# A change to a kernel

A Trainium2 kernel in raw Bass. Each change is traced through the code before it is run; then its result is given, and at the end why.

## The inputs

From the reference program:

~~~python
kernel_name = 'mk_pixart_seq_d4_seqx_r8_5ee1e1'
~~~

The reference program's inputs, by name, type and shape:

~~~text
x: float32 [16, 128, 128]
cond_1024: float32 [16, 128]
ctx_1024: float32 [16, 77, 128]
mask_BxS2_bf1: bool [16, 77]
mask_SxS_bk0: bool [128, 128]
L0_xcond_W_mod: float32 [128, 768]
L0_xcond_b_mod: float32 [768]
L0_xcond_W_qkv: float32 [128, 384]
L0_xcond_b_qkv: float32 [384]
L0_xcond_W_proj: float32 [128, 128]
L0_xcond_b_proj: float32 [128]
L0_xcond_W_qc: float32 [128, 128]
L0_xcond_b_qc: float32 [128]
L0_xcond_W_kvc: float32 [128, 256]
L0_xcond_b_kvc: float32 [256]
L0_xcond_W_cproj: float32 [128, 128]
L0_xcond_b_cproj: float32 [128]
L0_xcond_W_mlp1: float32 [128, 512]
L0_xcond_b_mlp1: float32 [512]
L0_xcond_W_mlp2: float32 [512, 128]
L0_xcond_b_mlp2: float32 [128]
L1_xcond_adaln_w: float32 [128, 768]
L1_xcond_adaln_b: float32 [768]
L1_xcond_qkv_w: float32 [128, 384]
L1_xcond_qkv_b: float32 [384]
L1_xcond_sa_proj_w: float32 [128, 128]
L1_xcond_sa_proj_b: float32 [128]
L1_xcond_q_w: float32 [128, 128]
L1_xcond_q_b: float32 [128]
L1_xcond_kv_w: float32 [128, 256]
L1_xcond_kv_b: float32 [256]
L1_xcond_ca_proj_w: float32 [128, 128]
L1_xcond_ca_proj_b: float32 [128]
L1_xcond_fc1_w: float32 [128, 512]
L1_xcond_fc1_b: float32 [512]
L1_xcond_fc2_w: float32 [512, 128]
L1_xcond_fc2_b: float32 [128]
L2_xcond_ln1_w: float32 [256, 128]
L2_xcond_ln1_b: float32 [256]
L2_xcond_ln2_w: float32 [256, 128]
L2_xcond_ln2_b: float32 [256]
L2_xcond_ln3_w: float32 [256, 128]
L2_xcond_ln3_b: float32 [256]
L2_xcond_qkv_w: float32 [384, 128]
L2_xcond_sa_out_w: float32 [128, 128]
L2_xcond_q_w: float32 [128, 128]
L2_xcond_k_w: float32 [128, 128]
L2_xcond_v_w: float32 [128, 128]
L2_xcond_ca_out_w: float32 [128, 128]
L2_xcond_ffn_w1: float32 [512, 128]
L2_xcond_ffn_b1: float32 [512]
L2_xcond_ffn_w2: float32 [128, 512]
L2_xcond_ffn_b2: float32 [128]
L3_xcond_adaLN_W: float32 [128, 1152]
L3_xcond_adaLN_b: float32 [1152]
L3_xcond_norm1_w: float32 [128]
L3_xcond_qkv_W: float32 [128, 384]
L3_xcond_attn_out_W: float32 [128, 128]
L3_xcond_normc_w: float32 [128]
L3_xcond_cq_W: float32 [128, 128]
L3_xcond_ck_W: float32 [128, 128]
L3_xcond_cv_W: float32 [128, 128]
L3_xcond_co_W: float32 [128, 128]
L3_xcond_norm2_w: float32 [128]
L3_xcond_mlp_W1: float32 [128, 512]
L3_xcond_mlp_b1: float32 [512]
L3_xcond_mlp_W2: float32 [512, 128]
L3_xcond_mlp_b2: float32 [128]
~~~

## The kernel

This version passes the check below. Parts that the changes do not touch are left out, as marked.

~~~python
from contextlib import ExitStack
import numpy as np
import concourse.bass as bass
from concourse import mybir
ALU = mybir.AluOpType
ACT = mybir.ActivationFunctionType
AX = mybir.AxisListType
F32 = mybir.dt.float32
BF16 = mybir.dt.bfloat16
U8 = mybir.dt.uint8
B, N, D = 16, 128, 128
H, HD = 16, 8
C = 77
FF = 512
NC = FF // D
GB = 2
GROUPS = B // GB
TOK = GB * N
HG = 4
NHG = H // HG
PARTS = 3
STACK = (3, 2, 1)
LOADS = 32 * len(STACK)
VT, VW = 6, 32
ONE_AT = 24
TILE_HEADS = [[0, 1, 2], [3, 4, 5], [6, 7, 8], [9, 10, 11], [12, 13], [14, 15]]
OUT_HEADS = [TILE_HEADS[t][k] for k in range(3) for t in range(4)] + [12, 14, 13, 15]
SCALE = float(HD) ** -0.5
BIG = 3.3895313892515355e38
SELF, CROSS, MLP = range(3)
def phase(kind, layer, **more):
    p = dict(kind=kind, layer=layer, mod=None, gate=None, bias=None, qk=None, rope=None, mask=False, eps=0,
             gelu=None)
    p.update(more)
    return p
PHASES = [
# ... lines 37 to 49 left out
NMOD, NGATE, NBIAS, NLAYER, NROPE = 10, 7, 8, 4, 3
NEXT = dict(unit=0, att=0, mlp=0, rope=0, gated=0, cross=0)
for p_ in PHASES:
    p_.update({k + "0": v for k, v in NEXT.items()})
    NEXT["unit"] += GROUPS
    NEXT["att"] += GROUPS * (p_["kind"] != MLP)
    NEXT["mlp"] += GROUPS * (p_["kind"] == MLP)
    NEXT["rope"] += GROUPS * (p_["rope"] is not None)
    NEXT["gated"] += GROUPS * (p_["gate"] is not None)
    NEXT["cross"] += GROUPS * (p_["kind"] == CROSS)
class Unit:
    def __init__(self, p, i, parity):
        self.p, self.i, self.par = p, i, parity
        self.kind, self.layer = p["kind"], p["layer"]
        self.T = N if self.kind == SELF else C
        self.attends = self.kind != MLP
    def n(self, sort="unit"):
        return self.p[sort + "0"] + self.i
    def seq(self, b=0):
        return GB * self.i + b
def static(n):
    if 0 <= n < GROUPS * len(PHASES):
        return Unit(PHASES[n // GROUPS], n % GROUPS, n % 2)
    return None
def alone(unit, n):
    unit(*[static(m) for m in (n - 1, n, n + 1, n + 2)])
def run(eng, unit):
    for k, p in enumerate(PHASES):
        first = GROUPS * k
        alone(unit, first)
        alone(unit, first + 1)
        with eng.Fori(1, GROUPS // 2 - 1) as pair:
            for odd in range(2):
                unit(*[Unit(p, pair * 2 + (odd + m), (odd + m) % 2) for m in (-1, 0, 1, 2)])
        alone(unit, first + GROUPS - 2)
        alone(unit, first + GROUPS - 1)
    alone(unit, GROUPS * len(PHASES))
VC = VT * VW
WQ, WK, WV, WO, CQ, CK, CV, CO, W1, W2, WEND = np.cumsum([0, D, D, VC, D, D, D, VC, D, FF, FF]).tolist()
def build(nc, x, cond_t, ctx_tok, ctx_t, w, wrot, modw, modb, gatew, gateb, normw, colb, rowb, rowv, mlpb,
          smask, cmask, cmask_t, ident, identb, jmask4, sel, ropec, ropes, out):
    with ExitStack() as ctx:
        def sb(name, shape, dt=F32):
            return ctx.enter_context(nc.sbuf_tensor(name, shape, dt))
        X = sb("X", [N, B, D])
        W = sb("W", [D, NLAYER, WEND])
        WR = sb("WR", [D, NROPE, 2, D])
        SCL = sb("SCL", [D, NMOD, B])
        SHF = sb("SHF", [D, NMOD, B])
        CTXT = sb("CTXT", [D, B * C])
        CTXN = sb("CTXN", [D, B * C])
        COLB = sb("COLB", [D, 8])
        ROWB = sb("ROWB", [N, NBIAS, D])
        ROWV = sb("ROWV", [N, 8, VC])
        MLPB = sb("MLPB", [D, NLAYER, NC])
        ID = sb("ID", [N, N])
        IDB = sb("IDB", [N, N], BF16)
        J4 = sb("J4", [N, HG])
        SEL = sb("SEL", [N, GB * NHG, N], BF16)
        RC = sb("RC", [D, NROPE, 2 * TOK])
        RS = sb("RS", [D, NROPE, 2 * TOK])
        SM = sb("SM", [N, N], BF16)
        CM = sb("CM", [N, B, C], BF16)
        CMT = sb("CMT", [C, B])
        ONE = sb("ONE", [N, N], BF16)
        NHALF = sb("NHALF", [N, GB])
        EPS = sb("EPS", [N, 2, GB])
        XN = sb("XN", [N, GB, D])
        ST = sb("STAT", [N, GB, 6])
        HOLD = sb("HOLD", [N, 1])
        HELD = sb("HELD", [N, 1])
        MV = sb("MV", [N, GB, 2])
        VE = sb("VE", [N, GB])
        RSTD = sb("RSTD", [N, GB])
        XNT = sb("XNT", [D, 2, TOK])
        GATE = sb("GATE", [N, 2, GB, D])
        CG = sb("CG", [D, 2, GB * C])
        CMG = sb("CMG", [N, 2, GB, C], BF16)
        CMTG = sb("CMTG", [C, 2, GB])
        WORK = sb("WORK", [D, 4, 2 * TOK])
        QKT, T1, T2, R1 = [WORK[:, k, :] for k in range(4)]
        PT = sb("PT", [D, PARTS, 2 * TOK], BF16)
        QH = sb("QH", [N, 2, H, TOK], BF16)
        KH = sb("KH", [N, 2, H * TOK], BF16)
        VX = sb("VX", [N, 2, GB, VC])
        VXC = sb("VXC", [N, 2, GB, VC])
        MX = sb("MX", [N, GB * H])
        MHL = sb("MHL", [N, 2, N // 2], BF16)
        MBD = sb("MBD", [N, 2, HG, N], BF16)
        PR = sb("PR", [N, GB, H * N])
        HT = sb("HT", [D, 2, NC, TOK])
        OSA = sb("OSA", [N, GB, 3 * N])
        OSB = sb("OSB", [N // 2, GB, 2 * N])
        RDEN = sb("RDEN", [N, H])
        OQ = sb("OQ", [N, GB, D])
        OT = sb("OT", [D, GB, N])
        YT = sb("YT", [N, 2, GB, D])
        CRAW = PR[:, 0, :].rearrange("p (b d) -> p b d", b=B)
        MODW = PR[:, 1, :]
        GATEW = HT[:, :, :, :].rearrange("p u c t -> p (u c t)")[:, 0:NGATE * D]
        G = WORK[0:B, :, :].rearrange("p a t -> p (a t)")[:, 0:2 * NGATE * D].rearrange("p (a c) -> p a c", a=2)
        CS = sb("CS", [D, 2, B])
        CT = sb("CT", [D, 3, B])
        MODB = sb("MODB", [D, 2 * NMOD])
        NORMW = sb("NORMW", [D, 3])
        MU8 = sb("MU8", [N, N + B], U8)
        CM8 = sb("CM8", [1, B * C], U8)
        gate_dram = nc.dram_tensor("gate_rows", (B, NGATE * D), F32, kind="Internal").ap()
        q_dram = nc.dram_tensor("q_parts", (2, PARTS, D, TOK), BF16, kind="Internal").ap()
        ks_dram = nc.dram_tensor("k_parts", (2, PARTS, D, TOK), BF16, kind="Internal").ap()
        kc_dram = nc.dram_tensor("k_context_parts", (2, PARTS, D, GB * C), BF16, kind="Internal").ap()
        SC = ctx.enter_context(nc.psum_tensor("SC", [N, 4, 512], F32))
        POA = ctx.enter_context(nc.psum_tensor("POA", [N, 512], F32))
        POB = ctx.enter_context(nc.psum_tensor("POB", [N, 512], F32))
        TP = ctx.enter_context(nc.psum_tensor("TP", [N, 2, 512], F32))
        TR, PY = TP[:, 0, :], TP[:, 1, :]
        PYOT = PY[:, 2 * D:3 * D]
        PYM = PY[:, 3 * D:3 * D + N // 2].bitcast(BF16)
# ... lines 168 to 173 left out
        names = ("cond_in mods_in gatew_in small_in ctx_in ctxt_in const_in wrot_in gate_out gate_in out_done "
                 "silu_exp silu_step cond_ready mod_psum mod_step mods_ready g_psum g_ready mask_ready const_set "
                 "wq_scaled cstats cmoments cvar crstd cn_ready ct_psum ct_ready "
                 "ln_stats ln_moments var_eps rstd_ready xn_ready xnt_psum xnt_ready cg_ready cm_ready "
                 "qk_psum v_psum rope_parts qkt_ready part1 rest1 part2 part3 parts_out qk_in v_ready "
                 "s_psum mx_ready neg_hi neg_ready m_psum mbd_ready st_psum p_ready o_psum oa_ready ob_ready "
                 "tr_psum rden_ready oq_ready ot_psum ot_ready y_psum yt_ready gated x_ready h_psum h_ready").split()
        S = {k: ctx.enter_context(nc.semaphore("s_" + k)) for k in names}
        x_in = [ctx.enter_context(nc.semaphore(f"s_x_in{i}")) for i in range(4)]
        w_in = [ctx.enter_context(nc.semaphore(f"s_w_in{i}")) for i in range(NLAYER)]
        block = ctx.enter_context(nc.Block())
        NCONST, NSMALL = 6, 9
        def wait(eng, name, value):
            if not isinstance(value, int) or value > 0:
                eng.wait_ge(S[name], value)
        def wl(layer, at, width=D):
            return W[:, layer, at:at + width]
        def weights(u):
            return (WQ, WK, WV, WO) if u.kind == SELF else (CQ, CK, CV, CO)
        def width(u):
            return TOK + GB * u.T
        def k_dram(u):
            return ks_dram if u.kind == SELF else kc_dram
        @block.sync
        def _(sp):
# ... lines 199 to 209 left out
            def ahead(*values):
                return [v if isinstance(v, int) else sp.to_reg(v) for v in values]
            def stack(u):
                a = u.n("att")
                loaded, split, left, used = ahead(LOADS * a, a + 1, 32 * (a + 1), 4 * (a - 1))
                wait(sp, "qk_in", loaded)
# ... lines 216 to 229 left out
            def gates(u):
                if u.p["gate"] is not None:
                    used, last = ahead(u.n() - 1, 16 * u.n("gated"))
                    wait(sp, "x_ready", used)
                    wait(sp, "gate_in", last)
                    at = u.p["gate"] * D
                    sp.dma_start(GATE[:, u.par, :, :],
                                 gate_dram[bass.ds(u.seq(), GB), at:at + D].partition_broadcast(N))\
                      .then_inc(S["gate_in"], 16)
            def unit(prev, u, nxt, nxt2):
                if nxt:
                    gates(nxt)
                if prev and prev.p is PHASES[-1]:
                    wait(sp, "x_ready", *ahead(prev.n() + 1))
                    sp.dma_start(out[bass.ds(prev.seq(), GB)].rearrange("b t d -> t b d"),
                                 X[:, bass.ds(prev.seq(), GB), :]).then_inc(S["out_done"], 16)
                if nxt2 and nxt2.attends:
                    stack(nxt2)
            alone(unit, -2)
            for layer in range(1, NLAYER):
# ... lines 250 to 256 left out
        def _(act):
# ... lines 258 to 279 left out
            with act.Fori(0, GROUPS) as i:
                act.wait_ge(S["ct_psum"], i + 1)
                act.activation(CTXN[:, bass.ds(GB * C * i, GB * C)], TR[:, 0:GB * C], ACT.Copy)\
                   .then_inc(S["ct_ready"], 1)
            def normed(u):
                wait(act, "xnt_psum", u.n() + 1)
                m = u.p["mod"]
                if m is None:
                    act.activation(XNT[:, u.par, :], TR[:, 0:TOK], ACT.Copy).then_inc(S["xnt_ready"], GB)
                    return
                for b in range(GB):
                    s = bass.ds(u.seq(b), 1)
                    act.activation(XNT[:, u.par, b * N:b * N + N], TR[:, b * N:b * N + N], ACT.Identity,
                                   bias=SHF[:, m, s], scale=SCL[:, m, s]).then_inc(S["xnt_ready"], 1)
            def qk(u):
                a, end = u.n("att"), width(u)
                if u.p["rope"] is None:
                    wait(act, "rest1", a)
                    wait(act, "qk_psum", a + 1)
                    if u.p["qk"] is None:
                        act.activation(QKT[:, 0:end], POB[:, 0:end], ACT.Copy).then_inc(S["qkt_ready"], 2)
                    else:
                        for k, (lo, hi) in enumerate(((0, TOK), (TOK, end))):
                            c = u.p["qk"] + k
                            act.activation(QKT[:, lo:hi], POB[:, lo:hi], ACT.Identity, bias=COLB[:, c:c + 1])\
                               .then_inc(S["qkt_ready"], 1)
                wait(act, "parts_out", 32 * a)
                wait(act, "qkt_ready", 2 * (a + 1))
                act.activation(PT[:, 0, 0:end], QKT[:, 0:end], ACT.Copy).then_inc(S["part1"], 1)
            def second_part(u):
                a, end = u.n("att"), width(u)
                wait(act, "rest1", a + 1)
                act.activation(PT[:, 1, 0:end], R1[:, 0:end], ACT.Copy).then_inc(S["part2"], 1)
            def transposed(u, b):
                wait(act, "ot_psum", 2 * u.n("att") + b + 1)
                act.activation(OT[:, b, :], PYOT, ACT.Copy).then_inc(S["ot_ready"], 1)
            def probabilities(u, k):
                b, pr = divmod(k, 2)
                more = {}
                if u.p["mask"] and u.kind == CROSS:
                    more = dict(bias=CMTG[:, u.par, b:b + 1])
                wait(act, "st_psum", 4 * u.n("att") + k + 1)
                act.activation(PR[0:u.T, b, pr * 1024:pr * 1024 + 1024], SC[0:u.T, 2:4, :],
                               ACT.Exp, **more).then_inc(S["p_ready"], 1)
            def outputs(u, b):
                wait(act, "o_psum", 2 * u.n("att") + b + 1)
                act.activation(OSA[:, b, :], POA[:, 0:3 * N], ACT.Copy).then_inc(S["oa_ready"], 1)
            def hidden(u):
                f = ACT.Gelu if u.p["gelu"] == "erf" else ACT.Gelu_apprx_tanh
                for c in range(NC):
                    wait(act, "h_psum", NC * u.n("mlp") + c + 1)
                    act.activation(HT[:, u.par, c, :], SC[:, c, 0:TOK], f,
                                   bias=MLPB[:, u.layer, c:c + 1]).then_inc(S["h_ready"], 1)
            def unit(prev, u, nxt, nxt2):
                late = prev and prev.attends
                now = u and u.attends
                ahead = nxt2 and nxt2.attends
                if now:
                    if u.p["mask"] and u.kind == CROSS:
                        wait(act, "cm_ready", 2 * (u.i + 1))
                    probabilities(u, 0)
                if late:
                    transposed(prev, 1)
                if now:
                    probabilities(u, 1)
                if nxt2:
                    normed(nxt2)
                if ahead:
                    qk(nxt2)
                if now:
                    probabilities(u, 2)
                if ahead:
                    second_part(nxt2)
                if now:
                    outputs(u, 0)
                    probabilities(u, 3)
                    transposed(u, 0)
                    outputs(u, 1)
                if nxt and not nxt.attends:
                    hidden(nxt)
            act.wait_ge(S["mods_ready"], 1)
            act.wait_ge(S["const_in"], 16 * NCONST)
            act.wait_ge(S["mask_ready"], 7)
            act.wait_ge(S["gate_out"], 16)
            alone(unit, -2)
            alone(unit, -1)
            run(act, unit)
        @block.gpsimd
        def _(pool):
            def hold():
                pool.tensor_tensor(HELD[:, :], NHALF[:, 0:1], NHALF[:, 0:1], ALU.mult)
            pool.memset(NHALF[:, :], -0.5).then_inc(S["const_set"], 1)
            pool.memset(EPS[:, 0, :], 1e-6).then_inc(S["const_set"], 1)
            pool.memset(EPS[:, 1, :], 1e-5).then_inc(S["const_set"], 1)
            pool.memset(ONE[:, :], 0.0).then_inc(S["const_set"], 1)
            pool.memset(CM[:, :, :], 0.0).then_inc(S["const_set"], 1)
            pool.wait_ge(S["const_set"], 5)
            pool.memset(ONE[0:1, :], 1.0).then_inc(S["const_set"], 1)
            pool.wait_ge(w_in[0], 16)
            for at in (WQ, CQ):
                pool.tensor_scalar(wl(0, at), wl(0, at), SCALE, None, ALU.mult).then_inc(S["wq_scaled"], 1)
            pool.memset(QH[:, :, :, :], 0.0).then_inc(S["const_set"], 1)
            pool.memset(KH[:, :, :], 0.0).then_inc(S["const_set"], 1)
            pool.memset(VXC[:, :, :, :], 0.0).then_inc(S["const_set"], 1)
            pool.memset(MHL[:, :, :], 0.0).then_inc(S["const_set"], 1)
            with pool.Fori(0, GROUPS) as i:
                pool.wait_ge(S["cmoments"], i + 1)
                pool.tensor_tensor(VE[0:C, :], MV[0:C, :, 1], EPS[0:C, 0, :], ALU.add).then_inc(S["cvar"], 1)
                pool.wait_ge(S["cvar"], i + 1)
                pool.tensor_tensor(RSTD[0:C, :], VE[0:C, :], NHALF[0:C, :], ALU.pow).then_inc(S["crstd"], 1)
            def moments(u):
                n = u.n()
                wait(pool, "ln_moments", n + 1)
                pool.tensor_tensor(VE[:, :], MV[:, :, 1], EPS[:, u.p["eps"], :], ALU.add).then_inc(S["var_eps"], 1)
                wait(pool, "var_eps", n + 1)
                pool.tensor_tensor(RSTD[:, :], VE[:, :], NHALF[:, :], ALU.pow).then_inc(S["rstd_ready"], 1)
                if u.kind == CROSS:
                    src = CTXN if u.layer == 0 else CTXT
                    pool.tensor_copy(CG[:, u.par, :], src[:, bass.ds(C * u.seq(), GB * C)]).then_inc(S["cg_ready"], 1)
            def third_part(u):
                a, end = u.n("att"), width(u)
                wait(pool, "part2", a + 1)
                pool.tensor_tensor(PT[:, 2, 0:end], R1[:, 0:end], PT[:, 1, 0:end], ALU.subtract)\
                    .then_inc(S["part3"], 1)
            def masks(u):
                wait(pool, "p_ready", 4 * (u.n("att") - 1))
                hold()
                pool.tensor_copy(CMG[:, u.par, :, :], CM[:, bass.ds(u.seq(), GB), :]).then_inc(S["cm_ready"], 1)
                pool.tensor_copy(CMTG[:, u.par, :], CMT[:, bass.ds(u.seq(), GB)]).then_inc(S["cm_ready"], 1)
            def add(u):
                mine = bass.ds(u.seq(), GB)
                wait(pool, "yt_ready", u.n() + 1)
                if u.p["gate"] is not None:
                    wait(pool, "gate_in", 16 * (u.n("gated") + 1))
                    pool.tensor_tensor(YT[:, u.par, :, :], YT[:, u.par, :, :], GATE[:, u.par, :, :], ALU.mult)\
                        .then_inc(S["gated"], 1)
                    wait(pool, "gated", u.n("gated") + 1)
                pool.tensor_tensor(X[:, mine, :], X[:, mine, :], YT[:, u.par, :, :], ALU.add).then_inc(S["x_ready"], 1)
            def unit(prev, u, nxt, nxt2):
                if nxt and nxt.kind == CROSS and nxt.p["mask"]:
                    masks(nxt)
                if nxt2:
                    moments(nxt2)
                if prev:
                    add(prev)
                if nxt2 and nxt2.attends:
                    third_part(nxt2)
            alone(unit, -2)
            alone(unit, -1)
# ... lines 429 to 442 left out
        def _(dve):
# ... lines 444 to 489 left out
            def stats(u):
                n = u.n()
                if u.p is not PHASES[0]:
                    dve.wait_ge(S["x_ready"], n - GROUPS + 1)
                for b in range(GB):
                    ins = dve.bn_stats(ST[:, b, :], X[:, bass.ds(u.seq(b), 1), :])
                ins.then_inc(S["ln_stats"], 1)
                wait(dve, "ln_stats", n + 1)
                dve.tensor_copy(HOLD[:, :], ST[:, 0, 0:1])
                for b in range(GB):
                    ins = dve.bn_aggr(MV[:, b, :], ST[:, b, :])
                ins.then_inc(S["ln_moments"], 1)
            def normalise(u):
                n = u.n()
                wait(dve, "rstd_ready", n + 1)
                wait(dve, "xnt_psum", n)
                for b in range(GB):
                    ins = dve.tensor_scalar(XN[:, b, :], X[:, bass.ds(u.seq(b), 1), :], MV[:, b, 0:1],
                                            RSTD[:, b:b + 1], ALU.subtract, ALU.mult)
                ins.then_inc(S["xn_ready"], 1)
            def residual(u):
                n = u.n()
                wait(dve, "y_psum", n + 1)
                wait(dve, "x_ready", n - 1)
                y = PY[:, 0:GB * D].rearrange("p (b d) -> p b d", b=GB)
                if u.p["bias"] is None:
                    dve.tensor_copy(YT[:, u.par, :, :], y).then_inc(S["yt_ready"], 1)
                else:
                    row = ROWB[:, u.p["bias"]:u.p["bias"] + 1, :].to_broadcast([N, GB, D])
                    dve.tensor_tensor(YT[:, u.par, :, :], y, row, ALU.add).then_inc(S["yt_ready"], 1)
            def v_tiles(u):
                a = u.n("att")
                wait(dve, "v_psum", a + 1)
                dst = VX if u.kind == SELF else VXC
                k = u.p["att0"] // GROUPS
                dve.tensor_tensor(dst[0:u.T, u.par, :, :], POA[0:u.T, 0:GB * VC].rearrange("p (b c) -> p b c", b=GB),
                                  ROWV[0:u.T, k:k + 1, :].to_broadcast([u.T, GB, VC]), ALU.add)\
                   .then_inc(S["v_ready"], 1)
            def rotated(u):
                a, end = u.n("att"), width(u)
                if u.p["rope"] is not None:
                    r = u.p["rope"]
                    wait(dve, "qk_psum", a + 1)
                    dve.tensor_tensor(T1[:, 0:end], POB[:, 0:end], RC[:, r, 0:end], ALU.mult)\
                       .then_inc(S["rope_parts"], 1)
                    dve.tensor_tensor(T2[:, 0:end], TR[:, 0:end], RS[:, r, 0:end], ALU.mult)\
                       .then_inc(S["rope_parts"], 1)
                    wait(dve, "rope_parts", 2 * (u.n("rope") + 1))
                    dve.tensor_tensor(QKT[:, 0:end], T1[:, 0:end], T2[:, 0:end], ALU.add)\
                       .then_inc(S["qkt_ready"], 2)
                wait(dve, "part1", a + 1)
                wait(dve, "part3", a)
                dve.tensor_tensor(R1[:, 0:end], QKT[:, 0:end], PT[:, 0, 0:end], ALU.subtract)\
                   .then_inc(S["rest1"], 1)
            def maxima(u, k):
                wait(dve, "s_psum", 4 * u.n("att") + k + 1)
                bank = SC[:, 0:2, 0:HG * u.T].rearrange("p g (h k) -> p g h k", h=HG)
                dve.tensor_reduce(MX[:, 8 * k:8 * k + 8].rearrange("p (g h) -> p g h", g=2), bank, AX.X, ALU.max)\
                   .then_inc(S["mx_ready"], 1)
            def divide(u, b):
                k = 2 * u.n("att") + b
                wait(dve, "tr_psum", k + 1)
                dve.reciprocal(RDEN[:, :], sums).then_inc(S["rden_ready"], 1)
                wait(dve, "rden_ready", k + 1)
                dve.tensor_tensor(OQ[:, b, 0:96].rearrange("p (i t d) -> p i t d", i=3, t=4), own_a,
                                  RDEN[:, 0:12].rearrange("p (i t) -> p i t", i=3).unsqueeze(3)
                                  .to_broadcast([N, 3, 4, HD]), ALU.mult)
                dve.tensor_tensor(OQ[:, b, 96:128].rearrange("p (i t d) -> p i t d", i=2, t=2), own_b,
                                  RDEN[:, 12:16].rearrange("p (i t) -> p i t", i=2).unsqueeze(3)
                                  .to_broadcast([N, 2, 2, HD]), ALU.mult).then_inc(S["oq_ready"], 1)
            def outputs(u, b):
                wait(dve, "o_psum", 2 * u.n("att") + b + 1)
                dve.tensor_copy(OSB[:, b, :], POB[0:N // 2, 0:2 * N]).then_inc(S["ob_ready"], 1)
            def negated(u):
                a = u.n("att")
                wait(dve, "mx_ready", 4 * (a + 1))
                dve.tensor_scalar(MHL[:, 0, 0:GB * H], MX[:, :], -1.0, None, ALU.mult).then_inc(S["neg_hi"], 1)
                wait(dve, "neg_hi", a + 1)
                dve.scalar_tensor_tensor(out=MHL[:, 1, 0:GB * H], in0=MX[:, :], scalar=-1.0, in1=MHL[:, 0, 0:GB * H],
                                         op0=ALU.mult, op1=ALU.subtract).then_inc(S["neg_ready"], 1)
            def spread(u):
                a = u.n("att")
                wait(dve, "m_psum", a + 1)
                dve.tensor_tensor(MBD[:, u.par, :, :], PYM.unsqueeze(1).to_broadcast([N, HG, N]),
                                  J4[:, :].unsqueeze(2).to_broadcast([N, HG, N]), ALU.mult).then_inc(S["mbd_ready"], 1)
            def unit(prev, u, nxt, nxt2):
                late = prev and prev.attends
                now = u and u.attends
                soon = nxt and nxt.attends
                ahead = nxt2 and nxt2.attends
                if soon:
                    v_tiles(nxt)
                if nxt2:
                    stats(nxt2)
                if late:
                    divide(prev, 1)
                if nxt2:
                    normalise(nxt2)
                if prev:
                    residual(prev)
                if soon:
                    maxima(nxt, 0)
                if ahead:
                    rotated(nxt2)
                if soon:
                    maxima(nxt, 1)
                if now:
                    outputs(u, 0)
                if soon:
                    maxima(nxt, 2)
                if now:
                    divide(u, 0)
                if soon:
                    maxima(nxt, 3)
                    negated(nxt)
                if now:
                    outputs(u, 1)
                if soon:
                    spread(nxt)
            dve.wait_ge(S["const_in"], 16 * NCONST)
            dve.wait_ge(S["const_set"], 10)
            for k in range(4):
                dve.wait_ge(x_in[k], 16)
            dve.wait_ge(S["gate_out"], 16)
            alone(unit, -2)
            alone(unit, -1)
            run(dve, unit)
        @block.tensor
        def _(pe):
            def mm(o, l, r, start=True, stop=True, **more):
                return pe.matmul(o, l, r, start=start, stop=stop, **more)
            pe.wait_ge(S["cond_ready"], 1)
            for part in range(2):
                pe.wait_ge(S["mods_in"], 16 * (part + 1))
                for k in range(NMOD):
                    at = part * 256 + k * B
                    last = mm(PY[:, at:at + B], MODW[:, k * D:k * D + D], CS[:, 0 if k < 4 else 1, :])
                last.then_inc(S["mod_psum"], 1)
                pe.wait_ge(S["mod_step"], part + 1)
            pe.wait_ge(S["gatew_in"], 32)
            mm(SC[0:B, 0, 0:4 * D], CS[:, 0, :], GATEW[:, 0:4 * D]).then_inc(S["g_psum"], 1)
            mm(SC[0:B, 1, 0:3 * D], CS[:, 1, :], GATEW[:, 4 * D:7 * D]).then_inc(S["g_psum"], 1)
            pe.wait_ge(S["const_in"], 16 * NCONST)
            with pe.Fori(0, GROUPS) as i:
                pe.wait_ge(S["cn_ready"], i + 1)
                pe.wait_ge(S["ct_ready"], i)
                for b in range(GB):
                    last = pe.transpose(TR[:, b * C:b * C + C], XN[0:C, b, :], ID[0:C, 0:C])
                last.then_inc(S["ct_psum"], 1)
            pe.wait_ge(S["ct_ready"], GROUPS)
            pe.wait_ge(S["g_ready"], 2)
            pe.wait_ge(S["const_set"], 10)
            def normed(u):
                wait(pe, "xnt_ready", GB * u.n())
                wait(pe, "xn_ready", u.n() + 1)
                for b in range(GB):
                    last = pe.transpose(TR[:, b * N:b * N + N], XN[:, b, :], ID[:, :])
                last.then_inc(S["xnt_psum"], 1)
            def source(u):
                return XNT[:, u.par, :] if u.kind == SELF else CG[:, u.par, :]
            def project_v(u):
                wait(pe, "oa_ready", 2 * (u.n("att") - 1))
                for b in range(GB):
                    last = mm(POA[0:u.T, b * VC:b * VC + VC], source(u)[:, b * u.T:b * u.T + u.T],
                              wl(u.layer, weights(u)[2], VC))
                last.then_inc(S["v_psum"], 1)
            def project_qk(u):
                wq, wk = [wl(u.layer, k) for k in weights(u)[:2]]
                x, src, end = XNT[:, u.par, :], source(u)[:, 0:GB * u.T], width(u)
                wait(pe, "xnt_ready", GB * (u.n() + 1))
                if u.kind == CROSS:
                    wait(pe, "cg_ready", u.n("cross") + 1)
                wait(pe, "ob_ready", 2 * (u.n("att") - 2))
                if isinstance(u.i, int) and u.i == 0:
                    layer = u.layer
                    pe.wait_ge(w_in[layer], 16)
                    pe.wait_ge(S["wq_scaled"], 2 * layer + 2 if layer < 2 else 2 * NLAYER + NROPE)
                last = mm(POB[:, 0:TOK], wq, x)
                last = mm(POB[:, TOK:end], wk, src)
                if u.p["rope"] is not None:
                    mm(TR[:, 0:TOK], WR[:, u.p["rope"], 0, :], x)
                    last = mm(TR[:, TOK:end], WR[:, u.p["rope"], 1, :], src)
                last.then_inc(S["qk_psum"], 1)
            def keys(u, h, b):
                k = KH[:, u.par, 0:H * GB * u.T].rearrange("p (h t) -> p h t", h=H)
                return k[:, h, b * u.T:b * u.T + u.T]
            def scores(u, k):
                b, a = k // 2, u.n("att")
                if k == 0:
                    wait(pe, "qk_in", LOADS * (a + 1))
                    if u.p["mask"] and u.kind == CROSS:
                        wait(pe, "cm_ready", 2 * (u.i + 1))
                wait(pe, "mx_ready", 4 * a + k)
                masked = u.p["mask"]
                for bank in range(2):
                    g = 2 * (k % 2) + bank
                    whole = SC[:, bank, 0:HG * u.T].rearrange("p (h k) -> p h k", h=HG)
                    if masked and u.kind == SELF:
                        mm(whole, IDB[:, :], SM[:, :].unsqueeze(1).to_broadcast([N, HG, N]), stop=False,
                           skip_group_check=True)
                    elif masked:
                        mm(whole, ONE[:, :], CMG[:, u.par, b:b + 1, :].to_broadcast([N, HG, C]), stop=False,
                           skip_group_check=True)
                    for j in range(HG):
                        last = mm(whole[:, j, :], QH[:, u.par, HG * g + j, b * N:b * N + N], keys(u, HG * g + j, b),
                                  start=not masked, skip_group_check=masked)
                last.then_inc(S["s_psum"], 1)
            def shifted(u, k):
                b, pr = divmod(k, 2)
                a = u.n("att")
                wait(pe, "p_ready", 4 * a + k)
                masked = u.p["mask"] and u.kind == SELF
                for bank in range(2):
                    g = 2 * pr + bank
                    dst = SC[0:u.T, 2 + bank, :].rearrange("p (h q) -> p h q", h=HG)
                    if masked:
                        mm(dst, SM[:, :], IDB[:, :].unsqueeze(1).to_broadcast([N, HG, N]), stop=False,
                           skip_group_check=True)
                    else:
                        mm(dst, SEL[:, NHG * b + g, 0:u.T], MBD[:, u.par, :, :], stop=False, skip_group_check=True)
                    for j in range(HG):
                        last = mm(dst[:, j, :], keys(u, HG * g + j, b), QH[:, u.par, HG * g + j, b * N:b * N + N],
                                  start=False, stop=not masked, skip_group_check=True)
                    if masked:
                        last = mm(dst, SEL[:, NHG * b + g, 0:u.T], MBD[:, u.par, :, :], start=False, skip_group_check=True)
                last.then_inc(S["st_psum"], 1)
            def values(u, b):
                wait(pe, "p_ready", 4 * u.n("att") + 2 * b + 2)
                v = (VX if u.kind == SELF else VXC)[:, u.par, b, :]
                for t, heads in enumerate(TILE_HEADS):
                    bank, row = (POA, t) if t < 4 else (POB, t - 4)
                    n = len(heads) * N
                    last = mm(bank[VW * row:VW * row + VW, 0:n], v[:, VW * t:VW * t + VW],
                              PR[:, b, heads[0] * N:heads[0] * N + n])
                last.then_inc(S["o_psum"], 1)
            def to_rows(u, b):
                k = 2 * u.n("att") + b
                wait(pe, "oa_ready", k + 1)
                wait(pe, "ob_ready", k + 1)
                for i in range(3):
                    pe.transpose(TR[:, i * N:i * N + N], OSA[:, b, i * N:i * N + N], ID[:, :])
                for i in range(2):
                    at = 3 * N + i * N // 2
                    last = pe.transpose(TR[:, at:at + N // 2], OSB[:, b, i * N:i * N + N], ID[0:N // 2, 0:N // 2])
                last.then_inc(S["tr_psum"], 1)
            def to_features(u, b):
                wait(pe, "oq_ready", 2 * u.n("att") + b + 1)
                pe.transpose(PYOT, OQ[:, b, :], ID[:, :]).then_inc(S["ot_psum"], 1)
            def project_out(u, b):
                wait(pe, "ot_ready", 2 * u.n("att") + b + 1)
                last = mm(PY[:, b * D:b * D + D], OT[:, b, :], wl(u.layer, weights(u)[3]))
                if b == GB - 1:
                    last.then_inc(S["y_psum"], 1)
            def hidden(u, chunks):
                for c in chunks:
                    wait(pe, "h_ready", NC * (u.n("mlp") - 1) + c + 1)
                    mm(SC[:, c, 0:TOK], wl(u.layer, W1 + c * D), XNT[:, u.par, :]).then_inc(S["h_psum"], 1)
            def mlp_out(u):
                wait(pe, "h_ready", NC * (u.n("mlp") + 1))
                wait(pe, "yt_ready", u.n())
                for b in range(GB):
                    for c in range(NC):
                        last = mm(PY[:, b * D:b * D + D], HT[:, u.par, c, b * N:b * N + N], wl(u.layer, W2 + c * D),
                                  start=c == 0, stop=c == NC - 1)
                last.then_inc(S["y_psum"], 1)
            def unit(prev, u, nxt, nxt2):
                late = prev and prev.attends
                now = u and u.attends
                soon = nxt and nxt.attends
                ahead = nxt2 and nxt2.attends
                if now:
                    wait(pe, "mbd_ready", u.n("att") + 1)
                    shifted(u, 0)
                if late:
                    to_rows(prev, 1)
                if now:
                    shifted(u, 1)
                if late:
                    to_features(prev, 1)
                if nxt and not soon and not now:
                    wait(pe, "xnt_ready", GB * (nxt.n() + 1))
                    hidden(nxt, range(NC))
                if late:
                    project_out(prev, 1)
                if u and not now:
                    mlp_out(u)
                if nxt2:
                    normed(nxt2)
                if soon:
                    scores(nxt, 0)
                if ahead:
                    project_qk(nxt2)
                if now:
                    shifted(u, 2)
                if soon:
                    scores(nxt, 1)
                if now:
                    if soon:
                        wait(pe, "v_ready", nxt.n("att") + 1)
                    if ahead:
                        wait(pe, "qkt_ready", 2 * (nxt2.n("att") + 1))
                    values(u, 0)
                    shifted(u, 3)
                if soon:
                    scores(nxt, 2)
                if now:
                    wait(pe, "xnt_ready", GB * (u.n() + 3))
                    to_rows(u, 0)
                if soon:
                    scores(nxt, 3)
                if now:
                    values(u, 1)
                    wait(pe, "yt_ready", u.n())
                    to_features(u, 0)
                    project_out(u, 0)
                if soon:
                    wait(pe, "neg_ready", nxt.n("att") + 1)
                    pe.transpose(PYM, MHL[:, :, :].rearrange("p a c -> p (a c)"), IDB[:, :]).then_inc(S["m_psum"], 1)
                if ahead:
                    project_v(nxt2)
                if nxt and not soon and now:
                    hidden(nxt, range(NC))
            alone(unit, -2)
            alone(unit, -1)
            run(pe, unit)
def kernel(**inputs):
    import ml_dtypes
    import concourse.bacc as bacc
    from concourse.bass_utils import run_bass_kernel_spmd
    t = {k: np.asarray(v) for k, v in inputs.items()}
    L = [{k[9:]: v for k, v in t.items() if k.startswith(f"L{n}_xcond_")} for n in range(4)]
    a, b, c, d = L
    def cut(m, n):
        return m[..., n * D:(n + 1) * D]
    by_width = np.arange(D).reshape(H, HD).T.reshape(-1)
    swap = np.arange(D).reshape(H, 2, HD // 2)[:, ::-1].reshape(-1)[by_width]
    outs = np.concatenate([np.arange(h * HD, h * HD + HD) for h in OUT_HEADS])
    def tiles(m, one=0.0):
        r = np.zeros(m.shape[:-1] + (VT, VW), m.dtype)
        for k, heads in enumerate(TILE_HEADS):
            r[..., k, 0:HD * len(heads)] = m[..., heads[0] * HD:(heads[-1] + 1) * HD]
        r[..., ONE_AT] = one
        return r.reshape(m.shape[:-1] + (VC,))
    def blocks(wt):
        return np.concatenate([wt[k * D:k * D + D] for k in range(NC)], axis=1)
    def layer(q, k, v, o, cq, ck, cv, co, w1, w2):
        return np.concatenate([q[:, by_width], k[:, by_width], tiles(v), o[outs], cq[:, by_width], ck[:, by_width],
                               tiles(cv), co[outs], w1, blocks(w2)], axis=1)
    qkv2 = c["qkv_w"].T
    w = np.stack([
        layer(*[cut(a["W_qkv"], n) for n in range(3)], a["W_proj"], a["W_qc"], cut(a["W_kvc"], 0), cut(a["W_kvc"], 1),
              a["W_cproj"], a["W_mlp1"], a["W_mlp2"]),
        layer(*[cut(b["qkv_w"], n) for n in range(3)], b["sa_proj_w"], b["q_w"], cut(b["kv_w"], 0), cut(b["kv_w"], 1),
              b["ca_proj_w"], b["fc1_w"], b["fc2_w"]),
        layer(*[cut(qkv2, n) for n in range(3)], c["sa_out_w"].T, c["q_w"].T, c["k_w"].T, c["v_w"].T,
              c["ca_out_w"].T, c["ffn_w1"].T, c["ffn_w2"].T),
        layer(*[cut(d["qkv_W"], n) for n in range(3)], d["attn_out_W"], d["cq_W"], d["ck_W"], d["cv_W"],
              d["co_W"], d["mlp_W1"], d["mlp_W2"]),
    ])
    wrot = np.stack([m[:, swap] for m in (cut(qkv2, 0), cut(qkv2, 1), c["q_w"].T, c["k_w"].T, cut(d["qkv_W"], 0),
                                          cut(d["qkv_W"], 1))], axis=1).reshape(D, NROPE, 2, D)
    lns = [(c[f"ln{k}_w"].T, c[f"ln{k}_b"]) for k in (1, 2, 3)]
    scale = [(a["W_mod"], a["b_mod"], 1), (a["W_mod"], a["b_mod"], 4), (b["adaln_w"], b["adaln_b"], 1),
             (b["adaln_w"], b["adaln_b"], 4)] + [(x, y, 0) for x, y in lns] + \
            [(d["adaLN_W"], d["adaLN_b"], k) for k in (1, 4, 7)]
    shift = [(a["W_mod"], a["b_mod"], 0), (a["W_mod"], a["b_mod"], 3), (b["adaln_w"], b["adaln_b"], 0),
             (b["adaln_w"], b["adaln_b"], 3)] + [(x, y, 1) for x, y in lns] + \
            [(d["adaLN_W"], d["adaLN_b"], k) for k in (0, 3, 6)]
    gate = [(a["W_mod"], a["b_mod"], 2), (a["W_mod"], a["b_mod"], 5), (b["adaln_w"], b["adaln_b"], 2),
            (b["adaln_w"], b["adaln_b"], 5)] + [(d["adaLN_W"], d["adaLN_b"], k) for k in (2, 5, 8)]
    modw = np.concatenate([cut(x, n) for x, _, n in scale + shift], axis=1)
    modb = np.stack([cut(y, n) for _, y, n in scale + shift], axis=1)
    gatew = np.concatenate([cut(x, n) for x, _, n in gate], axis=1)
    gateb = np.concatenate([cut(y, n) for _, y, n in gate])
    colb = np.stack([m[by_width] for m in (cut(a["b_qkv"], 0), cut(a["b_qkv"], 1), a["b_qc"], cut(a["b_kvc"], 0),
                                           cut(b["qkv_b"], 0), cut(b["qkv_b"], 1), b["q_b"], cut(b["kv_b"], 0))],
# ... lines 866 to 868 left out
    rowv = np.stack([tiles(m, 1.0) for m in (cut(a["b_qkv"], 2), cut(a["b_kvc"], 1), cut(b["qkv_b"], 2),
                                             cut(b["kv_b"], 1))] + [tiles(np.zeros(D, np.float32), 1.0)] * 4)
    mlpb = np.stack([x.reshape(NC, D).T for x in (a["b_mlp1"], b["fc1_b"], c["ffn_b1"], d["mlp_b1"])], axis=1)
    row = np.arange(N)
    jmask4 = (row[:, None] % HG == np.arange(HG)).astype(np.float32)
# ... lines 874 to 880 left out
    pos[0] = np.tile(tok, 2 * GB)
    pos[1, :TOK] = np.tile(tok, GB)
    pos[1, TOK:TOK + GB * C] = np.tile(np.arange(C), GB)
    pos[2] = np.tile(tok % (N // 2), 2 * GB)
# ... lines 885 to 897 left out
    args = {k[3:]: nc.dram_tensor(k, v.shape, mybir.dt.from_np(v.dtype), kind="ExternalInput").ap()
            for k, v in arrays.items()}
    out = nc.dram_tensor("out", (B, N, D), F32, kind="ExternalOutput").ap()
# ... lines 901 to 904 left out
~~~

## The check

Each version is built for the chip and then run in the instruction-level simulator with its race detector on. The run must end, and the outputs must be finite and agree with the reference within bounds. A version can fail by a data race, a semaphore race, a deadlock, NaN or inf, wrong values, a read of memory that it has not written, or a refusal by the build. The simulator fills memory that was never written with NaN and refuses most reads of bytes that still belong to an earlier tile.

## Change 1, to the kernel above

~~~diff
--- before.py
+++ after.py
@@ -339,21 +339,23 @@
                         wait(act, "cm_ready", 2 * (u.i + 1))
                     probabilities(u, 0)
                 if late:
+                    transposed(prev, 0)
+                if now:
+                    probabilities(u, 1)
+                if late:
                     transposed(prev, 1)
-                if now:
-                    probabilities(u, 1)
                 if nxt2:
                     normed(nxt2)
+                if now:
+                    probabilities(u, 2)
                 if ahead:
                     qk(nxt2)
                 if now:
-                    probabilities(u, 2)
+                    probabilities(u, 3)
                 if ahead:
                     second_part(nxt2)
                 if now:
                     outputs(u, 0)
-                    probabilities(u, 3)
-                    transposed(u, 0)
                     outputs(u, 1)
                 if nxt and not nxt.attends:
                     hidden(nxt)
@@ -579,26 +581,26 @@
                 ahead = nxt2 and nxt2.attends
                 if soon:
                     v_tiles(nxt)
+                if late:
+                    divide(prev, 0)
                 if nxt2:
                     stats(nxt2)
+                if soon:
+                    maxima(nxt, 0)
                 if late:
                     divide(prev, 1)
                 if nxt2:
                     normalise(nxt2)
+                if soon:
+                    maxima(nxt, 1)
                 if prev:
                     residual(prev)
                 if soon:
-                    maxima(nxt, 0)
+                    maxima(nxt, 2)
                 if ahead:
                     rotated(nxt2)
-                if soon:
-                    maxima(nxt, 1)
                 if now:
                     outputs(u, 0)
-                if soon:
-                    maxima(nxt, 2)
-                if now:
-                    divide(u, 0)
                 if soon:
                     maxima(nxt, 3)
                     negated(nxt)
@@ -757,51 +759,56 @@
                 now = u and u.attends
                 soon = nxt and nxt.attends
                 ahead = nxt2 and nxt2.attends
+                if late:
+                    wait(pe, "qkt_ready", 2 * (prev.n("att") + 1))
+                    to_rows(prev, 0)
                 if now:
                     wait(pe, "mbd_ready", u.n("att") + 1)
                     shifted(u, 0)
+                if soon:
+                    if u and not now:
+                        wait(pe, "h_ready", NC * (u.n("mlp") + 1))
+                    scores(nxt, 0)
+                if late:
+                    wait(pe, "yt_ready", prev.n())
+                    to_features(prev, 0)
+                if now:
+                    shifted(u, 1)
                 if late:
                     to_rows(prev, 1)
-                if now:
-                    shifted(u, 1)
-                if late:
-                    to_features(prev, 1)
                 if nxt and not soon and not now:
                     wait(pe, "xnt_ready", GB * (nxt.n() + 1))
                     hidden(nxt, range(NC))
+                if soon:
+                    scores(nxt, 1)
+                if late:
+                    project_out(prev, 0)
+                    to_features(prev, 1)
+                if nxt2:
+                    normed(nxt2)
+                if now:
+                    shifted(u, 2)
                 if late:
                     project_out(prev, 1)
                 if u and not now:
                     mlp_out(u)
-                if nxt2:
-                    normed(nxt2)
-                if soon:
-                    scores(nxt, 0)
                 if ahead:
                     project_qk(nxt2)
-                if now:
-                    shifted(u, 2)
-                if soon:
-                    scores(nxt, 1)
-                if now:
+                if soon:
+                    scores(nxt, 2)
+                if now:
+                    shifted(u, 3)
                     if soon:
                         wait(pe, "v_ready", nxt.n("att") + 1)
                     if ahead:
                         wait(pe, "qkt_ready", 2 * (nxt2.n("att") + 1))
                     values(u, 0)
-                    shifted(u, 3)
-                if soon:
-                    scores(nxt, 2)
-                if now:
-                    wait(pe, "xnt_ready", GB * (u.n() + 3))
-                    to_rows(u, 0)
                 if soon:
                     scores(nxt, 3)
                 if now:
+                    wait(pe, "oa_ready", 2 * u.n("att") + 1)
+                    wait(pe, "ob_ready", 2 * u.n("att") + 1)
                     values(u, 1)
-                    wait(pe, "yt_ready", u.n())
-                    to_features(u, 0)
-                    project_out(u, 0)
                 if soon:
                     wait(pe, "neg_ready", nxt.n("att") + 1)
                     pe.transpose(PYM, MHL[:, :, :].rearrange("p a c -> p (a c)"), IDB[:, :]).then_inc(S["m_psum"], 1)
~~~

### Trace

1. The diff, hunk by hunk.
 - ACT `unit`: `transposed(prev, 0)` replaces `transposed(u, 0)`, one unit later. `probabilities` 1 to 3 move earlier relative to `normed`, `qk` and `second_part`. Touches PY, OT, SC banks 2-3, TR.
 - DVE `unit`: `divide(prev, 0)` replaces `divide(u, 0)`; the four `maxima` are spread differently. Touches TR, RDEN, OQ, MX, SC banks 0-1.
 - PE `unit`: `to_rows`, `to_features` and `project_out` of half 0 move to the next unit. `scores` and `shifted` are reordered. Waits removed: `xnt_ready` at `GB * (u.n() + 3)` and `yt_ready` at `u.n()`. Waits added: `qkt_ready`, `yt_ready` at `prev.n()`, `h_ready`, and `oa_ready`/`ob_ready` before `values(u, 1)`.

Call the unit number t: prev=t-1, u=t, nxt=t+1, nxt2=t+2. Take a middle trip inside an attention phase, where u has attention index a.

2. TR (TP bank 0) with the moved `to_rows(prev, 0)`. Its earlier writer in unit t-1 is `normed(t+1)`, read by ACT, and possibly the rope matmuls of `project_qk(t+1)`, read by DVE. The added wait `qkt_ready, 2 * (prev.n("att") + 1)` names prev, not t+1. Does it protect anything? It is already met. Protection comes from elsewhere: PE in unit t-1 executed `wait(pe, "qkt_ready", 2 * (nxt2.n("att") + 1))`, whose nxt2 is t+1, before `values(u, 0)`. That count follows both rope reads, because QKT is formed after `rope_parts`.

3. The same bank when t+1 is an MLP unit: `ahead` was false in t-1, so no `qkt_ready` wait ran, and the old `xnt_ready` wait is gone. ACT in t-1 runs `normed(nxt2)` before `probabilities(u, 2)` and `(u, 3)`. PE `values(u, 1)` waits `p_ready` 4a'+4, a' being the index of t-1, given by the later ACT instruction. The Trainium skill's PSUM page calls the ScalarE and VectorE queues strict FIFO, so that ACT read is over. `to_rows` also waits `oa_ready`, later still on ACT.

4. TR inside the unit. `to_rows(prev, 1)` follows `to_features(prev, 0)`, which waits `oq_ready` for half 0, so `divide(prev, 0)` has read TR. `normed(nxt2)` follows `to_features(prev, 1)`, which waits for half 1. `project_qk` then waits `xnt_ready` for nxt2 before its rope writes. TR has no open pair.

5. With `late` false (u the last MLP unit before a rope SELF phase), can `normed(nxt2)` overwrite TR while `rotated(nxt)` reads it? `normed` waits `xn_ready` n+1, given by `normalise(nxt2)`, which DVE runs after the preceding unit's `rotated`. Closed.

6. PY bank. `to_features(prev, 0)` needs `residual(t-2)` finished: `wait(pe, "yt_ready", prev.n())` states exactly that. It also needs `spread(u)` finished reading PYM: when u attends, `mbd_ready` was awaited earlier in the unit; when u is MLP, no spread exists. `project_out(prev, 0)` waits `ot_ready` 1 beyond the base, so ACT is off the bank. `to_features(prev, 1)` comes next, and `project_out(prev, 1)` waits the second `ot_ready`. The PE work between these goes to SC or TR.

7. PYM without the old `yt_ready` wait: PE transposes into PY at the unit's end while DVE may be reading PY in `residual(prev)`? PE first waits `neg_ready` for nxt. DVE order is `residual(prev)`, `maxima(nxt, 2)`, ..., `negated(nxt)`; the final `negated` instruction gives that count and in turn waits on `mx_ready` and `neg_hi`. The read is therefore over. For an MLP u, `mlp_out` waits `yt_ready` at `u.n()`.

8. PSUM flags in PY. The transpose of half 1 clears bits after half 0's projected data was written. The skill says clearing affects bits, not data; each `project_out` is a single matmul with start true, and `mlp_out` runs each four-matmul group without interruption. Both halves survive.

9. SC. `scores(nxt, 0)` now precedes `mlp_out` when u is MLP; ACT could still be reading hidden chunks in banks 0-1. The new `wait(pe, "h_ready", NC * (u.n("mlp") + 1))` covers all four chunks. With nxt MLP and u attending, `hidden(nxt)` comes after `values(u, 1)`, whose `p_ready` 4a+4 ends the reads of banks 2-3; `mbd_ready` ended the maxima reads of 0-1. Its XNT input was covered by the removed wait; `normed(nxt2)` waits `xnt_ready` at `GB * nxt2.n()`, equal to `GB * (nxt.n() + 1)`. Covered, as nxt2 exists there.

10. POA and POB. `values(u, 0)` waits `v_ready` for nxt and `qkt_ready` for nxt2, and `to_rows(prev, 1)` already awaited the previous outputs. `values(u, 1)` overwrites both banks: ACT and DVE must have evacuated half 0. The added `oa_ready` and `ob_ready` at 2a+1 say so, replacing those that were inside `to_rows(u, 0)`. `project_qk(nxt2)` waits `ob_ready` for everything through prev.

11. SBUF reuse. OSA and OSB half 0 are rewritten by outputs after `o_psum` of the next unit, behind `to_rows(prev, 0)` on PE. OQ is rewritten after a later `tr_psum`; OT after a later `ot_psum`, behind the old `project_out`. RDEN: `divide(prev, 1)` writes it after the half 0 multiplies on the same FIFO, and `tr_psum` for half 1 itself needed `oq_ready` of half 0.

12. Deadlock, PE followed in order. `scores(t+1, 0)` needs loads from SP unit t-1, whose `gates(t)` waits `x_ready` t-1, hence `add(t-2)`; its residual and projection lie in unit t-1. The body of `stack` is partly left out; its printed value `4 * (a - 1)` counts att units through that two back, complete in t-1.
 `to_features(prev, 0)` needs `divide(prev, 0)`, behind `v_tiles` only, fed by t-1. `scores(nxt, 1)` needs `maxima(nxt, 0)`, ahead of `divide(prev, 1)`. `project_out(prev, 0)` needs ACT `transposed(prev, 0)`, behind `probabilities(u, 0)`, whose `shifted` was issued. `to_features(prev, 1)` needs `divide(prev, 1)`, after `maxima(nxt, 0)`: available. `normed` needs `normalise`, next on DVE, with Pool `moments` fed by `stats`.

13. Remaining cycle check. `shifted(u, 2)` needs `probabilities(u, 1)`, after `transposed(prev, 0)`. `project_qk` needs ACT `normed`, after `transposed(prev, 1)`. `scores(nxt, 2)` needs `maxima(nxt, 1)`. `shifted(u, 3)` needs `probabilities(u, 2)`, now before `qk`. The `qkt_ready` wait for a rope unit needs `rotated`, behind `residual(prev)` (y_psum already issued) and `maxima(nxt, 2)` (scores 2 already issued). `oa_ready` needs `second_part`, fed by `rest1`; `ob_ready` needs `outputs(u, 0)`, placed before `maxima(nxt, 3)`. `neg_ready` needs scores 3, issued. No cycle appears.

14. Ends. At t=-1, u is None, so `u and not now` is falsy and `scores(0, 0)` uses loads from t=-2. At t=0 prev is None. PHASES is left out, but the last unit's tail still runs in the extra `alone` call. At a CROSS phase, `masks(nxt)` waits `p_ready` of units already finished by PE and ACT, so no added dependency arises.

15. Weighing: the riskiest access is the PYM transpose after losing `yt_ready`, closed by `wait(pe, "neg_ready", nxt.n("att") + 1)` with `residual(prev)` ahead of `negated` on DVE. Next is `to_rows(prev, 0)` on TR, closed by `p_ready` and the preceding unit's `qkt_ready`. No printed line gives a race, cycle or changed value; the forecast is a pass, with residual risk in the omitted SP lines.

Verdict before the run: it passes the check (chance of passing: 88 in 100).

### Result

The version passed the check.

## Why change 1 passed

A near version failed with a data race:

~~~text
PsumBankConflict: PSUM bank conflict (core 0): PE WRITE(SC) and the earlier Activation READ(SC) both use PSUM bank 0, partitions 0-31, and nothing orders them: the earlier instruction is Activation instruction #295 and engine PE is only synchronized with Activation instructions through #294.
Prior Instruction I-1955 : ACT Activation wait:S[s_h_psum]>=29 out=[dt.float32@HT_set+1024:[[2048, 128], [1, 256]]] in=[dt.float32@SC_set:[[2048, 128], [1, 256]], dt.float32@MLPB_set:[[16, 128], [1, 1]], 1, 0] func=ActivationFunctionType.Gelu_apprx_tanh  update:S[s_h_ready]++1
[cut]
~~~

From that version to this one:

~~~diff
--- before.py
+++ after.py
@@ -767,4 +767,6 @@
                     shifted(u, 0)
                 if soon:
+                    if u and not now:
+                        wait(pe, "h_ready", NC * (u.n("mlp") + 1))
                     scores(nxt, 0)
                 if late:
~~~

The change moves `scores(nxt, 0)` ahead of `mlp_out(u)`. Where u is the last MLP unit and nxt attends, PE then writes SC banks 0-1, which `hidden(u)` filled and ACT may still be reading through Gelu. In the kernel before the change, `mlp_out(u)` stood first and its `wait(pe, "h_ready", NC * (u.n("mlp") + 1))` covered this. The changed version repeats that wait before the scores.

The near version lacks only those two lines. Its message names a PE write to SC bank 0 and Activation #295, a Gelu read waiting `s_h_psum>=29`. By the code 29 = 4·7 + 0 + 1, which is chunk 0 of MLP unit 7. PE's own waits in `hidden` for that unit reach only h_ready 4·6 + 4 = 28, the last chunk of unit 6. Between that chunk and #295 ACT still runs `normed`, `qk` and `second_part` for the attention unit that comes next, so #294 is likely its `second_part`. The added wait asks for 4·8 = 32, so all four reads are over.

The deciding rule is in the message and in the Trainium skill's PSUM page: two engines may not use one bank and quadrant at once. That page gives `PSUM_COLLISION` for a TensorE write against a ScalarE read, so the near version's fault is a real hazard; it was not run on a chip.

The other moved accesses keep waits: `neg_ready` before PYM, `oa_ready` and `ob_ready` before `values(u, 1)`.

The trace in hindsight. The forecast was right. Step 9 decided it: it asked whether ACT could still be reading hidden chunks in banks 0-1 and closed that with the new `h_ready` wait, the very line the near version lacks. Recounted against the code, one clause is false, without effect on the verdict: step 1 has `probabilities` 1 to 3 move earlier relative to `normed`, `qk` and `second_part`, but none passes `normed`; `probabilities(u, 1)` passes only `transposed(prev, 1)`, `probabilities(u, 2)` passes `qk`, and `probabilities(u, 3)` passes `second_part` and `outputs(u, 0)`. In step 15 the PYM transpose is ranked as the riskiest access, while the near version broke at the SC write; both are closed by printed waits. The pass settles, for the simulator, the doubts of steps 12 and 14 about the left-out body of `stack` and the left-out PHASES: no deadlock arose there.

To carry over. When a PSUM write is moved ahead of a block in a software pipeline, list the waits inside that block and check the phase-boundary units, where the bank's previous reader belongs to another kind of unit.
